# A change to a kernel

A Trainium2 kernel in raw Bass. Each change is traced through the code before it is run; then its result is given, and at the end why.

## The inputs

From the reference program:

~~~python
kernel_name = 'mk_metaformer_d4_conv_nhwc256_r4_afb31f'
~~~

The reference program's inputs, by name, type and shape:

~~~text
x: float32 [16, 16, 16, 64]
L0_conv_w1: float32 [64]
L0_conv_b1: float32 [1]
L0_conv_w2: float32 [64]
L0_conv_b2: float32 [1]
L0_conv_w3: float32 [64]
L0_conv_b3: float32 [1]
L0_ffn_attention_mask: float32 [8, 1, 1, 1024]
L0_ffn_wr: float32 [64, 1]
L0_ffn_br: float32 [1]
L0_ffn_w1: float32 [64, 256]
L0_ffn_b1: float32 [256]
L0_ffn_w2: float32 [256, 64]
L0_ffn_b2: float32 [64]
L1_conv_om_kernel: float32 [3, 3, 64, 27]
L1_conv_om_bias: float32 [27]
L1_conv_kernel: float32 [576, 64]
L1_conv_bias: float32 [64]
L1_ffn_gate_w: float32 [64, 8]
L1_ffn_gate_b: float32 [8]
L1_ffn_W1: float32 [8, 64, 128]
L1_ffn_b1: float32 [8, 128]
L1_ffn_W2: float32 [8, 128, 64]
L1_ffn_b2: float32 [8, 64]
L2_conv_W: float32 [64, 64]
L2_ffn_router_w: float32 [8, 64]
L2_ffn_w1: float32 [8, 64, 64]
L2_ffn_b1: float32 [8, 64]
L2_ffn_w2: float32 [8, 64, 64]
L2_ffn_b2: float32 [8, 64]
L3_conv_w: float32 [64, 64, 3, 3]
L3_conv_b: float32 [64]
L3_conv_u1: complex64 [64, 1, 1, 1]
L3_conv_u2: complex64 [1, 64, 1, 1]
L3_conv_u3: complex64 [1, 1, 3, 1]
L3_ffn_Wr: float32 [64, 8]
L3_ffn_br: float32 [8]
L3_ffn_ln_g: float32 [8, 64]
L3_ffn_ln_b: float32 [8, 64]
L3_ffn_W1: float32 [8, 64, 256]
L3_ffn_b1: float32 [8, 256]
L3_ffn_W2: float32 [8, 256, 64]
L3_ffn_b2: float32 [8, 64]
~~~

## The kernel

This version passes the check below. Parts that the changes do not touch are left out, as marked.

~~~python
from contextlib import ExitStack
import concourse.bass as bass
from concourse import mybir
F32 = mybir.dt.float32
F32R = mybir.dt.float32r
BF16 = mybir.dt.bfloat16
I32 = mybir.dt.int32
ALU = mybir.AluOpType
ACT = mybir.ActivationFunctionType
AX = mybir.AxisListType
P = 128
C = 64
IMG = 16
NT = 4
BLK = NT * P
PIX = IMG * IMG
E = 8
# ... lines 18 to 26 left out
MOE = {3: 8, 5: 4, 7: 16}
CHUNK0 = {1: 0, 3: 16, 5: 80, 7: 112}
MOE0 = {3: 0, 5: 8, 7: 16}
PAIRS = E // 2
PAIR0 = {3: 0, 5: 32, 7: 64}
STEP0 = {0: 0, 1: 4, 2: 8, 5: 16}
CREDIT = 2
PAIR_CREDIT = 4
def units_of(s):
    if s == 5:
        return [(c,) for c in range(MOE[s])]
    return [(c, c + 1) for c in range(0, MOE[s], 2)]
# ... lines 39 to 45 left out
def metaformer(nc, a, out):
    ctx = ExitStack()
    with ctx:
        def sb(name, shape, dt=F32):
            return ctx.enter_context(nc.sbuf_tensor(name, shape, dt))
        def sem(name):
            return ctx.enter_context(nc.semaphore(name))
        banks = ctx.enter_context(nc.psum_tensor("banks", [P, 8, 512], F32))
        bank = [banks[:, i, :] for i in range(8)]
# ... lines 55 to 57 left out
        VT = [sb(f"VT{u}", [C, BLK]) for u in range(2)]
        VS = [sb(f"VS{u}", [P, BLK], F32R) for u in range(2)]
# ... lines 60 to 81 left out
        before = sb("before", [P, 2, PIX])
# ... lines 83 to 100 left out
        Ex = view(scratch, 4 * BLK, (NT, PIX))
# ... lines 102 to 110 left out
        wrow = sb("wrow", [P, BLK])
# ... lines 112 to 116 left out
        tmp = sb("tmp", [P, NT, C])
        OMK = view(scratch, 0, (TAPS, 3 * TAPS))
        OMK_hi = sb("OMK_hi", [P, TAPS, 3 * TAPS], F32R)
        OMK_lo = sb("OMK_lo", [P, TAPS, 3 * TAPS], F32R)
        omb = sb("omb", [3 * TAPS, 1])
        omt = sb("omt", [3 * TAPS, BLK])
        KC = view(scratch, 256, (TAPS, C))
        KC_hi = sb("KC_hi", [P, TAPS * C], F32R)
        KC_lo = sb("KC_lo", [P, TAPS * C], F32R)
        kcb = sb("kcb", [P, 1])
        emask = sb("emask", [P, NT, TAPS])
        mask = sb("mask", [P, NT, TAPS])
        hats = sb("hats", [P, 2, NT * TAPS, IMG])
        rest = sb("rest", [P, 2, NT * TAPS, IMG])
        offs = sb("offs", [P, NT, 2 * TAPS])
        HB = [sb(f"HB{u}", [P, NT * TAPS, HAT], BF16) for u in range(2)]
        HT = sb("HT", [HAT, 2, 2, BLK], BF16)
        XR = sb("XR", [P, 3, BLK])
        S = view(scratch, 0, (3, 2, BLK))
        Z = [view(region, u * NT * TAPS * C, (NT, TAPS * C)) for u in range(2)]
        Wg = {3: sb("Wg3", [P, E]), 5: sb("Wg5", [P, E]), 7: sb("Wg7", [C, E])}
        bg = {3: sb("bg3", [P, E]), 7: sb("bg7", [P, E])}
        W1 = {1: view(region, 0, (2, P)), 3: view(region, 256, (E, P)), 5: view(region, 1280, (E // 2, P)),
              7: view(region, 1792, (2 * E, P))}
        W1_hi = {s: sb(f"W1_hi{s}", [P, W1[s].shape[1], P], F32R) for s in W1}
        W1_lo = {s: sb(f"W1_lo{s}", [P, W1[s].shape[1], P], F32R) for s in W1}
        W2 = {3: sb("W2_3", [P, E, C]), 5: sb("W2_5", [P, E // 2, 2 * C]), 7: sb("W2_7", [P, 2 * E, C])}
        b1 = {3: sb("b1_3", [P, E]), 5: sb("b1_5", [P, E // 2]), 7: sb("b1_7", [P, 2 * E])}
        b2 = {3: sb("b2_3", [P, PAIRS]), 5: sb("b2_5", [P, PAIRS]), 7: sb("b2_7", [P, PAIRS])}
        wgrow = sb("wgrow", [E, C])
        lng = sb("lng", [E, 2, C])
        lngT = sb("lngT", [P, 2, E])
        hid = view(scratch, 0, (4, BLK))
        lg = sb("lg", [P, NT, E])
        ex = sb("ex", [P, NT, E])
        mx = sb("mx", [P, NT])
        sc = sb("sc", [P, NT, E])
        oh1 = sb("oh1", [P, NT, E])
        oh2 = sb("oh2", [P, NT, E])
        l2 = sb("l2", [P, NT, E])
        zz = sb("zz", [P, NT])
        m2 = sb("m2", [P, NT])
        ex2 = sb("ex2", [P, NT])
        cwf = sb("cwf", [P, NT, E])
        cw = [sb(f"cw{u}", [P, NT, 2 * E], F32R) for u in range(2)]
        cwT = sb("cwT", [2 * E, BLK], F32R)
# ... lines 163 to 168 stand in the diff
        inv2 = [sb(f"inv2{u}", [P, NT]) for u in range(2)]
        relu = [view(region, 2 * BLK * u, (2, BLK)) for u in range(2)]
        sim = [view(region, 2 * BLK * (2 + u), (2, BLK)) for u in range(2)]
        tval = [sb(f"tval{u}", [P, NT, C]) for u in range(2)]
        Ko = sb("Ko", [C, C, TAPS])
        Ki = sb("Ki", [C, TAPS, C])
        Ki_hi = sb("Ki_hi", [P, TAPS, C], F32R)
        Ki_lo = sb("Ki_lo", [P, TAPS, C], F32R)
        c6b = sb("c6b", [P, C])
        ct = sb("ct", [C, BLK])
        ubc = sb("ubc", [P, 3, 2])
        va = sb("va", [C, 2])
        vb = sb("vb", [C, 2])
        vc = sb("vc", [P, 2, 3])
        dc = sb("dc", [P, 2, 2, 3])
        qv = sb("qv", [P, 2, TAPS])
        T1 = sb("T1", [C, 2, TAPS])
        U = sb("U", [C, 3, TAPS])
        msum = sb("msum", [P, 2 * TAPS + 4])
        Mm = sb("Mm", [P, 2, TAPS])
        cp = sb("cp", [P, 2, 2, TAPS])
        cs = sb("cs", [P, 2, TAPS])
        cs3 = sb("cs3", [P, 2, 3])
        sqv = sb("sqv", [P, 2, 2, 3])
        sq3 = sb("sq3", [P, 2, 3])
        bsq = sb("bsq", [C, 2])
        asq = sb("asq", [C, 2])
        au = sb("au", [C, 2])
        nsq = sb("nsq", [P, 4])
        nrm = sb("nrm", [P, 4])
        half = sb("half", [P, 4])
        minus1 = sb("minus1", [P, 1])
        scl = sb("scl", [P, 12])
        invsig = sb("invsig", [P, 1])
        x_loaded = sem("x_loaded")
        first_loaded = sem("first_loaded")
        w_loaded = sem("w_loaded")
        w2_zeroed = sem("w2_zeroed")
        vec_step = sem("vec_step")
        pool_step = sem("pool_step")
        consts_ready = sem("consts_ready")
        set_pe = sem("set_pe")
        set_vec = sem("set_vec")
        var_ready = sem("var_ready")
        rstd_ready = sem("rstd_ready")
        v_ready = sem("v_ready")
        v_turned = sem("v_turned")
        vt_ready = sem("vt_ready")
        var2_ready = sem("var2_ready")
        rstd2_ready = sem("rstd2_ready")
        xn_ready = sem("xn_ready")
        xn_turned = sem("xn_turned")
        xt_ready = sem("xt_ready")
        hi_ready = sem("hi_ready")
        vp_ready = sem("vp_ready")
        omt_psum = sem("omt_psum")
        omt_ready = sem("omt_ready")
        yt_ready = sem("yt_ready")
        y_turned = sem("y_turned")
        block_done = sem("block_done")
        a_rows = sem("a_rows")
        a_bias = sem("a_bias")
        a_exp = sem("a_exp")
        a_feat = sem("a_feat")
        a_gate = sem("a_gate")
        b_row = sem("b_row")
        h_psum = sem("h_psum")
        h_ready = sem("h_ready")
        l2_done = sem("l2_done")
        y_ready = sem("y_ready")
        logits_ready = sem("logits_ready")
        lg_ready = sem("lg_ready")
        ex_ready = sem("ex_ready")
        cw_ready = sem("cw_ready")
        cw_turned = sem("cw_turned")
        cwt_ready = sem("cwt_ready")
        wide_psum = sem("wide_psum")
# ... lines 246 to 251 stand in the diff
        dist_ready = sem("dist_ready")
        dist_abs = sem("dist_abs")
        hat_made = sem("hat_made")
        hb_ready = sem("hb_ready")
        hb_done = sem("hb_done")
        z_psum = sem("z_psum")
        z_copied = sem("z_copied")
        ht_psum = sem("ht_psum")
        ht_ready = sem("ht_ready")
        xr_psum = sem("xr_psum")
        xr_ready = sem("xr_ready")
        yr_psum = sem("yr_psum")
        s_ready = sem("s_ready")
        s_used = sem("s_used")
        e_psum = sem("e_psum")
        t_psum = sem("t_psum")
        relu_ready = sem("relu_ready")
        sim_ready = sem("sim_ready")
        tval_ready = sem("tval_ready")
        ch_req = sem("ch_req")
        ch_pe = sem("ch_pe")
        ch_act = sem("ch_act")
        sig_ready = sem("sig_ready")
        stored = sem("stored")
        x_v = a["x"].rearrange("b h w c -> (b h w) c").rearrange("(t p) c -> p t c", p=P)
        out_v = out.rearrange("b h w c -> (b h w) c").rearrange("(t p) c -> p t c", p=P)
        def row(ap):
            return ap.rearrange("(o n) -> o n", o=1)
        def col(ap):
            return ap.rearrange("(n o) -> n o", o=1)
        def bcast(ap, n):
            return row(ap).to_broadcast([n, ap.shape[0]])
        first_loads = [
            (gbias[:, 0:1], bcast(a["L0_conv_b1"], P)), (gbias[:, 1:2], bcast(a["L0_conv_b2"], P)),
            (gbias[:, 2:3], bcast(a["L0_conv_b3"], P)), (gbias[:, 3:4], bcast(a["L0_ffn_br"], P)),
            (Ko[:], a["L3_conv_w"].rearrange("o i h w -> o i (h w)")),
            (va[:], a["u1"]), (vb[:], a["u2"]),
            (ubc[:].rearrange("p h r -> p (h r)"), bcast(a["u3"].rearrange("h r -> (h r)"), P)),
        ]
        loads = [
            (W2b[:], a["L0_ffn_w2"].rearrange("(n p) c -> p n c", p=P)),
            (b1b[:], a["L0_ffn_b1"].rearrange("(n p) -> p n", p=P)), (b2b[:], row(a["L0_ffn_b2"])),
            (omb[:], col(a["L1_conv_om_bias"])),
            (bg[3][:], bcast(a["L1_ffn_gate_b"], P)),
            (W2[3][:], a["L1_ffn_W2"].rearrange("e h c -> h e c")),
            (b1[3][:], a["L1_ffn_b1"].rearrange("e h -> h e")),
# ... lines 298 to 339 left out
        def turned_hats(j):
            return bank[7][0:HAT, j * BLK // 2:(j + 1) * BLK // 2].bitcast(BF16)
# ... lines 342 to 357 left out
        def _(pool):
            steps = [0]
            def link(ins):
                steps[0] += 1
                ins.then_inc(pool_step, 1)
                pool.wait_ge(pool_step, steps[0])
# ... lines 364 to 479 left out
                add(nsq[:, 2:4], sums[:, :, 0], sums[:, :, 1])
                link(pool.tensor_tensor(nrm[:], nsq[:], half[:], ALU.pow))
                inverse(0, nrm[:, 0:1], None)
                inverse(1, nrm[:, 1:2], factor(0))
                mul(factor(3), factor(0), factor(1))
                mul(factor(4), factor(3), factor(0))
                inverse(5, nrm[:, 2:3], factor(4))
                mul(factor(6), factor(4), factor(5))
                mul(factor(7), factor(4), factor(6))
                inverse(8, nrm[:, 3:4], factor(7))
                mul(factor(9), factor(7), factor(8))
                mul(factor(10), factor(9), factor(6))
                pool.tensor_scalar(Mm[:].rearrange("p r k -> p (r k)"), msum[:, 0:2 * TAPS], factor(10), None, ALU.mult)
                pool.tensor_scalar(vc[:, 0], dc[:, 1, 0], factor(3), None, ALU.mult)
                pool.tensor_scalar(vc[:, 1], dc[:, 1, 1], factor(3), -1.0, ALU.mult, ALU.mult)
                link(pool.tensor_scalar(va[:], au[:], scl[0:C, 9:10], None, ALU.mult))
                pool.nop().then_inc(ch_req, 1)
            def rewind():
                pool.sem_clear(pool_step)
                steps[0] = 0
            pool.wait_ge(first_loaded, 16 * (2 + len(first_loads)))
            link(pool.tensor_scalar(vb[:, 1:2], vb[:, 1:2], -1.0, None, ALU.mult))
            link(pool.tensor_copy(vc[:], ubc[:].rearrange("p h r -> p r h")))
            pool.nop().then_inc(ch_req, 1)
            pool.wait_ge(ch_act, 2)
            link(pool.tensor_copy(Mm[:].rearrange("p r k -> p (r k)"), msum[:, 0:2 * TAPS]))
            rewind()
            def sigma():
                d_step()
                squares(1)
                link(pool.tensor_tensor(nrm[:, 0:1], nsq[:, 0:1], half[:, 0:1], ALU.pow))
                link(pool.tensor_scalar(factor(0), nrm[:, 0:1], 1e-12, None, ALU.add))
                link(pool.tensor_tensor(factor(1), nsq[:, 0:1], minus1[:], ALU.pow))
                pool.tensor_tensor(invsig[:], factor(0), factor(1), ALU.mult).then_inc(sig_ready, 1)
            def prep(b, s):
                if s == 8:
                    return
                pool.wait_ge(var_ready, b + (NB * s + 1))
                pool.tensor_tensor(rstd[:], vareps[:], neghalf[:], ALU.pow).then_inc(rstd_ready, 1)
                if s == 7:
                    pool.wait_ge(var2_ready, b + 1)
                    pool.tensor_tensor(rstd[:], vareps[:], neghalf[:], ALU.pow).then_inc(rstd2_ready, 1)
            def powers(m, s):
                pool.wait_ge(lg_ready, m + 1)
                if s == 3:
                    pool.tensor_tensor(ex[:].rearrange("p t e -> p (t e)"), euler[:],
# ... lines 526 to 531 stand in the diff
                    first_half = step is not None and (u == 0 or s == 2)
                    second_half = step is not None and (u == 1 or s == 2)
                    if s not in MOE and first_half:
                        seg1(step)
                    if s in (0, 1) and second_half:
                        seg3(step)
                    if u == 0:
                        prep(i * 2 + 2 - wrap, s_next)
                    elif not wrap:
                        prep(i * 2 + 3, s)
                    if s in MOE and first_half:
                        seg1(step)
                    if s in MOE and (u == 0 or not wrap):
# ... lines 545 to 555 stand in the diff
                prep(1, s)
                if s == 0:
                    front()
                    rewind()
                if s in MOE:
# ... lines 561 to 566 stand in the diff
            def copy_turned(dst, ready):
                for h in range(2):
                    ins = act.activation(dst.rearrange("c (m h n) -> c m h n", m=2, h=2)[:, :, h, :],
                                         bank[6][h * C:(h + 1) * C, 0:2 * P].rearrange("c (m n) -> c m n", m=2), ACT.Copy)
                ins.then_inc(ready, 1)
            def pad(b, s, u):
                act.wait_ge(vt_ready, b + (NB * s + 1))
                act.activation(VP[u][:, :, 1:IMG + 1, 1:IMG + 1],
                               VS[u][:].rearrange("c (m y x) -> c m y x", m=2, y=IMG), ACT.Copy).then_inc(vp_ready, 1)
            def prep_router(b, s, u):
                act.wait_ge(v_turned, b + (NB * s + 1 + CREDIT))
                if s in (4, 7):
                    copy_turned(VT[u][:], vt_ready)
            def prep(b, s, u, padded=True, routed=False):
                if not routed:
                    prep_router(b, s, u)
                if s == 7:
                    act.wait_ge(xn_turned, b + 1)
                if s in SPLIT0:
                    copy_turned(VS[u][0:C], hi_ready)
                if s in PADDED and padded:
                    pad(b, s, u)
            def slot1(n):
                act.wait_ge(ch_pe, n * 3 + 3)
                act.activation(T1[:], bank[6][0:C, 256:256 + 2 * TAPS].rearrange("p (k r) -> p r k", r=2),
                               ACT.Copy).then_inc(ch_act, 1)
            def slot2(n):
                act.wait_ge(ch_pe, n * 3 + 4)
                v = bank[6][0:C, 256:256 + 2 * TAPS].rearrange("p (k r) -> p r k", r=2)
                act.activation(U[:, 0, :], v[:, 1, :], ACT.Copy, scale=-1.0)
                act.activation(U[:, 1:3, :], v, ACT.Copy).then_inc(ch_act, 1)
            def slot3(n):
                act.wait_ge(ch_pe, n * 3 + 5)
                act.activation(msum[:], bank[6][:, 280:280 + 2 * TAPS + 4], ACT.Copy).then_inc(ch_act, 1)
            def prep_ahead(i, u, s, s_next, wrap):
                if u == 0 and s_next < 8:
                    prep(i * 2 + 2 - wrap, s_next, 0)
                elif u == 1 and not wrap:
                    prep(i * 2 + 3, s, 1)
            def gate_stage(i, s, s_next, wrap):
                for u in range(2):
                    b = i * 2 + u
                    act.wait_ge(a_bias, b + 1)
                    for t in range(NT):
                        ins = act.activation(Ex[:, t, :], bank[2 * u][:, (t // 2) * PIX:(t // 2 + 1) * PIX], ACT.Exp,
                                             bias=ebias[:, t:t + 1], scale=x1[:, t:t + 1],
# ... lines 613 to 620 left out
            def hidden(i, u, s, c, func, bias):
                per = 2 if s == 1 else MOE[s]
# ... lines 623 to 657 left out
            def ht_out(g, slot, taps):
                act.wait_ge(ht_psum, g + 1)
                act.activation(HT[:, slot, 0:taps, :].rearrange("r k n -> r (k n)"),
                               bank[7][0:HAT, 0:taps * BLK // 2].bitcast(BF16), ACT.Copy).then_inc(ht_ready, 1)
# ... lines 662 to 681 left out
            def deform_stage(i, s, s_next, wrap):
                for u in range(2):
# ... lines 684 to 706 left out
                    elif not wrap:
# ... lines 708 to 729 left out
            def gelus(i, u, s, unit):
                per = MOE[s]
# ... lines 732 to 740 left out
            def wide_out(p, j):
                act.wait_ge(wide_psum, p + 1)
                act.wait_ge(pair_used, p + 1)
                act.activation(cwide[:, j, :], bank[4][:, :], ACT.Copy).then_inc(wide_copied, 1)
            def expert_start(s):
                gelus(0, 0, s, units_of(s)[0])
                prep(1, s, 1)
                cw_out(MOE0[s])
            def expert_stage(i, s, s_next, wrap):
                units = units_of(s)
                for u in range(2):
                    m = i * 2 + (MOE0[s] + u)
                    p = i * (2 * PAIRS) + (PAIR0[s] + u * PAIRS)
                    more = u == 0 or not wrap
                    for q, unit in enumerate(units):
# ... lines 756 to 760 left out
                        elif more:
# ... lines 762 to 766 left out
                        if s == 7 and more and not (wrap and u == 0) and q == 5:
                            prep_router(i * 2 + (u + 2), s, u)
                    if u == 0 and s_next < 8:
                        prep(i * 2 + 2 - wrap, s_next, 0, routed=(s == 7))
                    elif u == 1 and not wrap:
                        prep(i * 2 + 3, s, 1, routed=(s == 7))
                    if more:
                        cw_out(m + 1)
            def similarities(m, u):
                for j in range(2):
                    act.wait_ge(e_psum, m + (j + 1))
                    act.activation(relu[u][:, j, :], bank[2 * u + j][:, :], ACT.Relu).then_inc(relu_ready, 1)
                act.wait_ge(relu_ready, m + 2)
                act.activation(sim[u].rearrange("p m n -> p (m n)"), relu[u].rearrange("p m n -> p (m n)"),
                               ACT.Square).then_inc(sim_ready, 1)
            def attention_stage(i, s, s_next, wrap):
                for u in range(2):
                    if u == 0 or not wrap:
                        similarities(i * 4 + 2 * (u + 1), 1 - u)
                    prep_ahead(i, u, s, s_next, wrap)
            def conv_stage(i, s, s_next, wrap):
                for u in range(2):
                    prep_ahead(i, u, s, s_next, wrap)
            act.preload_act_table(ACT.Exp)
            slot2(-1)
            act.wait_ge(ch_pe, 2)
            act.activation(msum[:, 0:2 * TAPS], bank[6][:, 280:280 + 2 * TAPS], ACT.Copy).then_inc(ch_act, 1)
            prep(0, 0, 0)
            prep(1, 0, 1)
            trips(act, 0, gate_stage)
            act.preload_act_table(ACT.Gelu_apprx_tanh)
            prep(1, 1, 1)
            trips(act, 1, topk_stage)
            act.preload_act_table(ACT.Exp)
            deform_start(2)
            trips(act, 2, deform_stage)
            act.preload_act_table(ACT.Gelu)
            for s, stage in enumerate((expert_stage, attention_stage, expert_stage, conv_stage, expert_stage), 3):
                if s in MOE:
                    expert_start(s)
                else:
                    prep(1, s, 1)
                if s == 4:
                    similarities(0, 0)
                trips(act, s, stage)
        @block.tensor
# ... lines 813 to 818 stand in the diff
            for k in range(TAPS):
                ins = pe.transpose(bank[k // 8][0:C, (k % 8) * C:(k % 8 + 1) * C], Ko[:, :, k], ident[0:C, 0:C])
            ins.then_inc(set_pe, 1)
            def later_weights():
                pe.wait_ge(w_loaded, 16 * len(loads))
                pe.transpose(bank[2][0:C, 0:E], wgrow[:], ident[0:E, 0:E])
                for j in range(2):
                    ins = pe.transpose(bank[2][0:C, E * (j + 1):E * (j + 2)], lng[:, j, :], ident[0:E, 0:E])
                ins.then_inc(set_pe, 1)
                pe.wait_ge(set_vec, 2)
                for c in range(MOE[7]):
                    ins = pe.matmul(bank[3][:, c:c + 1], W1[7][0:C, c, :], lngT[0:C, 1, c // 2:c // 2 + 1],
                                    start=True, stop=True)
                ins.then_inc(set_pe, 1)
                pe.wait_ge(set_vec, 3)
            def times(weights, vec):
                for k in range(TAPS):
                    ins = pe.matmul(bank[6][0:C, 256 + 2 * k:258 + 2 * k], weights(k), vec[:], start=True, stop=True)
                ins.then_inc(ch_pe, 1)
            def contract(vec):
                m = bank[6][:, 280:280 + 2 * TAPS]
                pe.matmul(m, vec[:, 0:1].to_broadcast([C, P]), U[:, 0:2, :].rearrange("p r k -> p (r k)"),
                          start=True, stop=False)
                pe.matmul(m, vec[:, 1:2].to_broadcast([C, P]), U[:, 1:3, :].rearrange("p r k -> p (r k)"),
                          start=False, stop=True).then_inc(ch_pe, 1)
            def slot1(n):
                pe.wait_ge(ch_req, n * 3 + 1)
                pe.matmul(bank[6][:, 276:277], ones[0:C, 0:P], ones[0:C, 0:1], start=True, stop=True)
                times(lambda k: Ko[:, :, k], va)
            def slot2(n):
                pe.wait_ge(ch_act, n * 3 + 3)
                pe.wait_ge(ch_req, n * 3 + 2)
                pe.matmul(bank[6][:, 298:300], ones[0:C, 0:P], bsq[:], start=True, stop=True)
                times(lambda k: Ki[:, k, :], vb)
            def slot3(n):
                pe.wait_ge(ch_act, n * 3 + 4)
                pe.wait_ge(ch_req, n * 3 + 3)
                pe.matmul(bank[6][:, 300:302], ones[0:C, 0:P], asq[:], start=True, stop=True)
                contract(au)
            pe.wait_ge(set_vec, 1)
            pe.wait_ge(ch_req, 1)
            times(lambda k: Ki[:, k, :], vb)
            pe.wait_ge(ch_act, 1)
            contract(va)
            pe.wait_ge(ch_act, 2)
            def turn_v(b, s, u):
# ... lines 865 to 884 left out
            def prep_ahead(part, i, u, s, s_next, wrap):
                if u == 0 and s_next < 8:
                    part(i * 2 + 2 - wrap, s_next, 0)
                elif u == 1 and not wrap:
# ... lines 889 to 1007 left out
            def deform_stage(i, s, s_next, wrap):
                for u in range(2):
# ... lines 1010 to 1020 left out
                    def tap(k):
# ... lines 1022 to 1026 left out
                        elif k % 2:
                            pe.wait_ge(s_ready, n + (k - 1 + 1 + 3))
                        elif k == 2:
# ... lines 1030 to 1066 left out
                    elif not wrap:
# ... lines 1068 to 1098 left out
                    if not wrap:
                        pe.wait_ge(vp_ready, b + 3)
                        pe.wait_ge(z_copied, z + NT)
                        offsets(u)
                        pe.wait_ge(omt_ready, b + 3)
                    pe.wait_ge(yt_ready, b + 1)
                    turn_output(bank[1][:, PIX:2 * PIX])
                    if not wrap:
                        turn_offsets()
            def logits(m, s, u):
                for t in range(NT):
                    v = VT[u][:, t * P:(t + 1) * P] if s == 7 else tokens(u, t)
                    ins = pe.matmul(bank[7][:, E * t:E * (t + 1)], v, Wg[s][:], start=True, stop=True)
                ins.then_inc(logits_ready, 1)
            def first(i, u, s, unit):
                per = MOE[s]
                for c in unit:
                    n = i * (2 * per) + (CHUNK0[s] + u * per + c)
                    w = weight_of(s, c)
                    pe.wait_ge(h_ready, n + 1)
                    exact(bank[c % 2][:, :], W1_hi[s][:, w, :], W1_lo[s][:, w, :], u % 2).then_inc(h_psum, 1)
            def second(i, u, s, q):
                per, units = MOE[s], units_of(s)
                unit = units[q]
                j = pair_of(s, unit[0])
                p = i * (2 * PAIRS) + (PAIR0[s] + u * PAIRS + j)
                opens = q == 0 or pair_of(s, units[q - 1][0]) != j
                closes = q + 1 == len(units) or pair_of(s, units[q + 1][0]) != j
                pe.wait_ge(h_ready, i * (2 * per) + (CHUNK0[s] + u * per + unit[-1] + 1 + CREDIT))
                if opens:
                    pe.wait_ge(pair_used, p + (PAIR_CREDIT - 1))
                for c in unit:
                    w = weight_of(s, c)
                    h = c % 2
                    y = bank[2 + j % 2][:, :] if s == 5 else bank[2 + j % 2][h * C:(h + 1) * C, :]
                    ins = pe.matmul(y, W2[s][:, w, :], hid[:, c % 4, :], start=opens, stop=closes, skip_group_check=True)
                    ins.then_inc(l2_done, 1)
            def turn_cw(m, p, u):
                pe.wait_ge(cw_ready, m + 1)
                pe.wait_ge(wide_copied, p + 1)
                for t in range(NT):
                    ins = pe.transpose(bank[4][0:2 * E, t * P:(t + 1) * P], cw[u][:, t, :].bitcast(F32), ident[:])
                ins.then_inc(cw_turned, 1)
            def widen(m, p, j):
                if j == 0:
                    pe.wait_ge(cwt_ready, m + 1)
# ... lines 1145 to 1157 stand in the diff
                    pe.wait_ge(xt_ready, 1)
                else:
                    pe.wait_ge(vt_ready, NB * s + 1)
                first(0, 0, s, units_of(s)[0])
                pe.wait_ge(vt_ready, NB * s + 1)
                logits(MOE0[s], s, 0)
                prep(1, s, 1)
                turn_cw(MOE0[s], PAIR0[s], 0)
            def expert_stage(i, s, s_next, wrap):
                units = units_of(s)
                for u in range(2):
                    b = i * 2 + u
                    m = b + MOE0[s]
                    p = i * (2 * PAIRS) + (PAIR0[s] + u * PAIRS)
                    more = u == 0 or not wrap
                    for q, unit in enumerate(units):
                        j = pair_of(s, unit[0])
                        if q == 0 or pair_of(s, units[q - 1][0]) != j:
                            widen(m, p + j, j)
                        if q + 1 < len(units):
                            first(i, u, s, units[q + 1])
                        elif more:
                            if s == 7:
                                pe.wait_ge(xt_ready, b + 2)
                            first(i, u + 1, s, units[0])
                        if q == 0 and more:
                            pe.wait_ge(vt_ready, b + (NB * s + 2))
                            pe.wait_ge(lg_ready, m + 1)
                            logits(m + 1, s, 1 - u)
                        second(i, u, s, q)
                        if s in STEP0 and q == 0:
                            if not more:
                                pe.wait_ge(vt_ready, NB * (s + 1) + 1)
                            (slot1 if u == 0 else slot3)(i + STEP0[s])
                        if s in STEP0 and u == 0 and q == 2:
                            slot2(i + STEP0[s])
                        if s == 7 and q == 5:
                            prep_ahead(turn_v, i, u, s, s_next, wrap)
                    if s in STEP0:
                        pe.wait_ge(ch_act, i * 3 + (3 * STEP0[s] + (4 if u == 0 else 5)))
                    if s != 7:
                        prep_ahead(turn_v, i, u, s, s_next, wrap)
# ... lines 1200 to 1206 stand in the diff
                                    start=True, stop=True)
                ins.then_inc(t_psum, 1)
                for t in range(NT):
                    m = t // 2
                    ins = pe.matmul(bank[2 * u + m][:, (t % 2) * PIX:(t % 2 + 1) * PIX], VT[u][:, t * P:(t + 1) * P],
                                    VT[u][:, m * PIX:(m + 1) * PIX], start=True, stop=True)
                    if t % 2:
                        ins.then_inc(e_psum, 1)
            def attention_start(s):
                attention_products(0)
                prep(1, s, 1)
            def attention_stage(i, s, s_next, wrap):
                for u in range(2):
                    b = i * 2 + u
                    if u == 0 or not wrap:
                        pe.wait_ge(vt_ready, b + (NB * s + 2))
                        pe.wait_ge(tval_ready, b + 1)
                        pe.wait_ge(relu_ready, i * 4 + (2 * u + 2))
                        attention_products(1 - u)
                    pe.wait_ge(block_done, b + (NB * s + 1))
                    pe.wait_ge(sim_ready, b + 1)
                    pe.wait_ge(tval_ready, b + 1)
                    for t in range(NT):
                        m = t // 2
                        for j in range(2):
                            o = j * PIX + (t % 2) * P
                            ins = pe.matmul(bank[4 + u][:, t * C:(t + 1) * C], sim[u][:, m, o:o + P], tval[u][:, 2 * m + j, :],
                                            start=(j == 0), stop=(j == 1))
                    ins.then_inc(y_ready, 1)
                    prep_ahead(prep, i, u, s, s_next, wrap)
            def conv_stage(i, s, s_next, wrap):
                for u in range(2):
                    b = i * 2 + u
                    pe.wait_ge(vp_ready, b + (NB + 1))
                    pe.wait_ge(block_done, b + (NB * s + 1))
                    for k in range(TAPS):
                        for j, kernel in enumerate((Ki_hi, Ki_lo)):
                            ins = pe.matmul(bank[4 + u][0:C, :], kernel[:, k, :], window(u, slice(0, 2), k),
                                            start=(k == 0 and j == 0), stop=(k == TAPS - 1 and j == 1))
                    ins.then_inc(y_ready, 1)
                    prep_ahead(prep, i, u, s, s_next, wrap)
                    pe.wait_ge(yt_ready, b + (NB + 1))
                    pe.matmul(bank[2 + u][:, PIX:PIX + 1], ones[0:C, 0:P], ones[0:C, 0:1], start=True, stop=True)
                    for t in range(NT):
                        ins = pe.transpose(bank[2 + u][:, t * C:(t + 1) * C], ct[:, t * P:(t + 1) * P], ident[0:C, 0:C])
                    ins.then_inc(y_turned, 1)
            prep(0, 0, 0)
            for s, stage in enumerate((gate_stage, topk_stage, deform_stage, expert_stage, attention_stage,
# ... lines 1255 to 1259 left out
                elif s in MOE:
                    expert_start(s)
                elif s == 0:
                    gate_start(s)
                elif s == 4:
# ... lines 1265 to 1271 left out
        def _(vec):
# ... lines 1273 to 1278 left out
            def link(ins):
                mark(ins)
                settle()
            def rewind():
                if steps[0]:
                    settle()
                vec.sem_clear(vec_step)
                steps[0] = 0
            vec.sem_inc(block_done, CREDIT)
            vec.sem_inc(h_ready, CREDIT)
            vec.sem_inc(pair_used, PAIR_CREDIT)
            vec.sem_inc(wide_copied, 1)
            vec.sem_inc(s_ready, 3)
# ... lines 1292 to 1297 left out
            mark(vec.tensor_tensor(fold[:], ident[:, 0:C], ident[:, C:P], ALU.add))
# ... lines 1299 to 1311 left out
            rewind()
            def later_weights():
# ... lines 1314 to 1334 left out
                mark(vec.tensor_tensor(b1[7][:], b1[7][:], bank[3][:, 0:MOE[7]], ALU.add))
# ... lines 1336 to 1342 left out
                rewind()
# ... lines 1344 to 1380 left out
            def ahead(part, i, u, s, s_next, wrap):
                if u == 0 and s_next < 8:
                    b, s2 = i * 2 + 2 - wrap, s_next
                elif u == 1 and not wrap:
# ... lines 1385 to 1393 left out
            def gate_stage(i, s, s_next, wrap):
                for u in range(2):
# ... lines 1396 to 1431 left out
                    rewind()
            def topk_stage(i, s, s_next, wrap):
                for u in range(2):
# ... lines 1435 to 1462 left out
                    rewind()
# ... lines 1464 to 1495 left out
            def products(n, k, p):
# ... lines 1497 to 1499 left out
                xr = XR[:, k % 3, :].rearrange("p (o n) -> p o n", o=1).to_broadcast([P, 2, BLK])
                vec.tensor_tensor(S[:, k % 3], pair(p), xr, ALU.mult).then_inc(s_ready, 1)
            def deform_start(s):
# ... lines 1503 to 1510 left out
                rewind()
            def deform_stage(i, s, s_next, wrap):
                for u in range(2):
# ... lines 1514 to 1548 left out
                    rewind()
# ... lines 1550 to 1573 left out
                link(vec.tensor_tensor(oh2[:], sc[:], wide(mx[:]), ALU.is_equal))
            def weigh(m, s, u):
                vec.wait_ge(ex_ready, m + 1)
                if s == 3:
                    mark(vec.tensor_reduce(zz[:], ex[:], AX.X, ALU.add))
                    link(vec.tensor_tensor(oh1[:], oh1[:], oh2[:], ALU.add))
                    mark(vec.reciprocal(zz[:], zz[:]))
                    link(vec.tensor_tensor(oh1[:], oh1[:], ex[:], ALU.mult))
                else:
                    mark(vec.tensor_scalar(zz[:], ex2[:], 1.0, None, ALU.add))
                    link(vec.tensor_tensor(oh2[:], oh2[:], wide(ex2[:]), ALU.mult))
                    mark(vec.reciprocal(zz[:], zz[:]))
                    link(vec.tensor_tensor(oh1[:], oh1[:], oh2[:], ALU.add))
                link(vec.tensor_tensor(cwf[:], oh1[:], wide(zz[:]), ALU.mult))
                link(vec.tensor_copy(cw[u][:, :, 0:E], cwf[:]))
                vec.tensor_tensor(cw[u][:, :, E:2 * E], cwf[:], cw[u][:, :, 0:E].bitcast(F32), ALU.subtract).then_inc(cw_ready, 1)
            def weight(i, j, s, u):
                per = MOE[s]
                last = max(c for c in range(per) if pair_of(s, c) == j)
                p = i * (2 * PAIRS) + (PAIR0[s] + u * PAIRS + j)
                vec.wait_ge(l2_done, i * (2 * per) + (CHUNK0[s] + u * per + last + 1 + 4))
                vec.wait_ge(wide_copied, p + 2)
                vec.scalar_tensor_tensor(weighted[:, u, j, :], bank[2 + j % 2][:, :], b2[s][:, j:j + 1], cwide[:, j, :],
                                         ALU.add, ALU.mult).then_inc(pair_used, 1)
            def expert_start(s):
                prep_stats(1, s)
                choose(MOE0[s], s)
                prep_norm(1, s, 1)
                weigh(MOE0[s], s, 0)
                prep_split(1, s, 1)
                rewind()
            def expert_stage(i, s, s_next, wrap):
                for u in range(2):
                    b = i * 2 + u
                    m = b + MOE0[s]
                    more = u == 0 or not wrap
                    ahead(prep_stats, i, u, s, s_next, wrap)
                    weight(i, 0, s, u)
                    if more:
                        choose(m + 1, s)
                    if s == 5:
                        link(vec.tensor_tensor(xblock(b), xblock(b), V[u][:], ALU.add))
                    weight(i, 1, s, u)
                    ahead(prep_norm, i, u, s, s_next, wrap)
                    weight(i, 2, s, u)
                    if more:
# ... lines 1620 to 1626 stand in the diff
                    vec.wait_ge(block_done, b + (NB * s + 1 + CREDIT))
            def attention_values(b, u):
                link(vec.tensor_tensor(tmp[:], V[u][:], V[u][:], ALU.mult))
                link(vec.tensor_reduce(ssq[:], tmp[:], AX.X, ALU.add))
                link(vec.tensor_scalar(ssq[:], ssq[:], 1e-12, None, ALU.max))
                link(vec.reciprocal(inv2[u][:], ssq[:]))
                vec.wait_ge(t_psum, b + 1)
                vec.tensor_tensor(tval[u][:], bank[7][:, 256:512].rearrange("p (t c) -> p t c", t=NT), scale_of(u),
                                  ALU.mult).then_inc(tval_ready, 1)
            def scale_of(u):
                return inv2[u][:].rearrange("p (t o) -> p t o", o=1).to_broadcast([P, NT, C])
            def attention_stage(i, s, s_next, wrap):
                for u in range(2):
                    b = i * 2 + u
                    ahead(prep_stats, i, u, s, s_next, wrap)
                    if u == 0 or not wrap:
                        attention_values(b + 1, 1 - u)
                    ahead(prep_norm, i, u, s, s_next, wrap)
                    vec.wait_ge(y_ready, b + 1)
                    link(vec.tensor_tensor(tmp[:], bank[4 + u][:, 0:256].rearrange("p (t c) -> p t c", t=NT), scale_of(u), ALU.mult))
                    vec.tensor_tensor(xblock(b), xblock(b), tmp[:], ALU.add).then_inc(block_done, 1)
                    ahead(prep_split, i, u, s, s_next, wrap)
                    rewind()
                    vec.wait_ge(block_done, b + (NB * s + 1 + CREDIT))
            def conv_stage(i, s, s_next, wrap):
                for u in range(2):
                    b = i * 2 + u
                    ahead(prep_stats, i, u, s, s_next, wrap)
                    link(vec.tensor_tensor(tmp[:], xblock(b), c6b[:].rearrange("p (o c) -> p o c", o=1).to_broadcast([P, NT, C]),
                                           ALU.add))
                    ahead(prep_norm, i, u, s, s_next, wrap)
                    ahead(prep_split, i, u, s, s_next, wrap)
                    vec.wait_ge(y_ready, b + (NB + 1))
                    vec.tensor_copy(ct[:], bank[4 + u][0:C, :]).then_inc(yt_ready, 1)
                    vec.wait_ge(sig_ready, 1)
                    vec.wait_ge(y_turned, b + (NB + 1))
                    vec.scalar_tensor_tensor(xblock(b), bank[2 + u][:, 0:PIX].rearrange("p (t c) -> p t c", t=NT),
                                             invsig[:, 0:1], tmp[:], ALU.mult, ALU.add).then_inc(block_done, 1)
                    rewind()
                    vec.wait_ge(block_done, b + (NB * s + 1 + CREDIT))
            prep_stats(0, 0)
            prep_norm(0, 0, 0)
            prep_split(0, 0, 0)
            rewind()
            for s, stage in enumerate((gate_stage, topk_stage, deform_stage, expert_stage, attention_stage,
                                       expert_stage, conv_stage, expert_stage)):
                if s == 2:
                    deform_start(s)
                elif s in MOE:
                    expert_start(s)
                else:
# ... lines 1678 to 1684 left out
                    rewind()
# ... lines 1686 to 1708 left out
~~~

## The check

Each version is built for the chip and then run in the instruction-level simulator with its race detector on. The run must end, and the outputs must be finite and agree with the reference within bounds. A version can fail by a data race, a semaphore race, a deadlock, NaN or inf, wrong values, a read of memory that it has not written, or a refusal by the build. The simulator fills memory that was never written with NaN and refuses most reads of bytes that still belong to an earlier tile.

## Change 1, to the kernel above

~~~diff
--- before.py
+++ after.py
@@ -163,6 +163,7 @@
         select = sb("select", [2 * E, PAIRS, P], F32R)
         cwide = sb("cwide", [P, PAIRS, BLK])
         weighted = sb("weighted", [P, 2, PAIRS, BLK])
+        summed = sb("summed", [P, 2, BLK])
         fold = sb("fold", [P, C])
         We = sb("We", [C, C])
         ssq = sb("ssq", [P, NT])
@@ -246,6 +247,7 @@
         wide_copied = sem("wide_copied")
         pair_used = sem("pair_used")
         out_psum = sem("out_psum")
+        sum_ready = sem("sum_ready")
         om_ready = sem("om_ready")
         emask_ready = sem("emask_ready")
         hat_ready = sem("hat_ready")
@@ -526,6 +528,15 @@
                                        lg[:].rearrange("p t e -> p (t e)"), ALU.pow).then_inc(ex_ready, 1)
                 else:
                     pool.tensor_tensor(ex2[:], euler[:, 0:NT], m2[:], ALU.pow).then_inc(ex_ready, 1)
+            def sum_pairs(i, s, u):
+                p = i * (2 * PAIRS) + (PAIR0[s] + u * PAIRS + PAIR_CREDIT)
+                m = i * 2 + (MOE0[s] + u)
+                for h in range(2):
+                    pool.wait_ge(pair_used, p + 2 * (h + 1))
+                    if h == 0:
+                        pool.wait_ge(out_psum, m + 1)
+                    link(pool.tensor_tensor(summed[:, h], weighted[:, u, 2 * h, :], weighted[:, u, 2 * h + 1, :], ALU.add))
+                pool.tensor_tensor(summed[:, 0], summed[:, 0], summed[:, 1], ALU.add).then_inc(sum_ready, 1)
             def body(i, s, s_next, wrap):
                 for u in range(2):
                     step = None if s not in STEP0 else i * 2 + (STEP0[s] + u) if s == 2 else i + STEP0[s]
@@ -545,11 +556,15 @@
                         powers(i * 2 + (MOE0[s] + u + 1), s)
                     if first_half:
                         seg2(step)
+                    if s in MOE:
+                        sum_pairs(i, s, u)
                     if s not in (0, 1) and second_half:
                         seg3(step)
                     if second_half:
                         if not (s == 5 and wrap):
                             front()
+                        rewind()
+                    elif s in (3, 7):
                         rewind()
             prep(0, 0)
             for s in range(8):
@@ -561,6 +576,7 @@
                     powers(MOE0[s], s)
                 if s == 6:
                     sigma()
+                    rewind()
                 trips(pool, s, body)
         @block.scalar
         def _(act):
@@ -813,6 +829,7 @@
         def _(pe):
             pe.sem_inc(v_turned, CREDIT)
             pe.sem_inc(l2_done, 4)
+            pe.sem_inc(out_psum, 1)
             pe.sem_inc(s_used, 3)
             pe.wait_ge(consts_ready, 2)
             pe.wait_ge(first_loaded, 16 * (2 + len(first_loads)))
@@ -1145,13 +1162,12 @@
                 else:
                     pe.wait_ge(wide_copied, p + 1)
                 pe.matmul(bank[4][:, :], select[:, j, :], cwT[:], start=True, stop=True).then_inc(wide_psum, 1)
-            def turn_back(b, p, s, u):
-                pe.wait_ge(pair_used, p + (PAIRS + PAIR_CREDIT))
+            def turn_back(b, m, s, u):
+                pe.wait_ge(sum_ready, m + 1)
                 pe.wait_ge(block_done, b + (NB * s + CREDIT))
                 for t in range(NT):
-                    for j in range(PAIRS):
-                        ins = pe.matmul(bank[5][:, t * C:(t + 1) * C], weighted[:, u, j, t * P:(t + 1) * P], fold[:],
-                                        start=(j == 0), stop=(j == PAIRS - 1))
+                    ins = pe.matmul(bank[5][:, t * C:(t + 1) * C], summed[:, 0, t * P:(t + 1) * P], fold[:],
+                                    start=True, stop=True)
                 ins.then_inc(out_psum, 1)
             def expert_start(s):
                 if s == 7:
@@ -1200,7 +1216,7 @@
                     prep_ahead(turn_xn, i, u, s, s_next, wrap)
                     if more:
                         turn_cw(m + 1, p + PAIRS, 1 - u)
-                    turn_back(b, p, s, u)
+                    turn_back(b, m, s, u)
             def attention_products(u):
                 for t in range(NT):
                     ins = pe.matmul(bank[7][:, 256 + t * C:256 + (t + 1) * C], VT[u][:, t * P:(t + 1) * P], We[:],
@@ -1620,7 +1636,7 @@
                         weigh(m + 1, s, 1 - u)
                     weight(i, 3, s, u)
                     ahead(prep_split, i, u, s, s_next, wrap)
-                    vec.wait_ge(out_psum, m + 1)
+                    vec.wait_ge(out_psum, m + 2)
                     vec.tensor_tensor(xblock(b), xblock(b), bank[5][:, 0:NT * C].rearrange("p (t c) -> p t c", t=NT),
                                       ALU.add).then_inc(block_done, 1)
                     rewind()
~~~

### Trace

1. The hunks in diff order:
- Adds `summed` [P, 2, BLK] F32 in SBUF, 2·512·4 = 4096 bytes per partition.
- Adds the semaphore `sum_ready`.
- Adds Pool `sum_pairs`: reads `weighted[:, u, 0..3]`, writes `summed`, waits on `pair_used` and `out_psum`, and increments `pool_step` and `sum_ready`.
- Pool `body` calls it after `seg2`; a `rewind()` is added for s in (3, 7).
- A `rewind()` follows `sigma()`.
- PE adds `sem_inc(out_psum, 1)`.
- `turn_back` takes m, waits on `sum_ready`, and issues one matmul per t from `summed[:, 0]` into bank 5.
- The call passes m.
- Vector waits for `out_psum` at m + 2.

2. `pair_used` values. Vector adds `PAIR_CREDIT` = 4, then each `weight` adds 1. In `sum_pairs`, p = 8i + PAIR0[s] + 4u + 4.
- For s=3, i=0, u=0, the waits are 6 and 8: pairs 0 and 1, then pairs 2 and 3.
- For u=1, they are 10 and 12.
- PAIR0[5] = 32 is 8 blocks of 4 pairs, so s=5, i=0, u=0 waits for 38 and 40. The middle trip i=2 of s=5, u=1 has p = 16+32+4+4 = 56 and waits for 58 and 60.
- The last block of s=7, i=3, u=1 has p = 24+64+4+4 = 96 and waits for 98 and 100. The total is 4 + 96 = 100, so the last count is met.

The increments ride on Vector instructions, whose queue the Trainium skill's PSUM page calls strict FIFO. The count therefore names the pairs.

3. `out_psum` values. The PE credit gives 1, and each `turn_back` adds 1. For block m, Pool waits for m+1 and Vector for m+2.
- Block m=0: Pool passes on the credit alone, and Vector needs 2, which is the credit plus turn_back 0.
- Block m=9 (s=5, i=0, u=1): Pool needs 10, the credit plus turn_backs 0 to 8.
- Last block, m=23: Vector needs 25 = 1 + 24.

Could a matmul increment stand in for the credit? The `sem_inc` stands at the head of the PE stream, ahead of the stream's waits, and turn_back 0 needs a `sum_ready` that Pool gives only after passing its own wait for 1. The credit precedes the matmul increments.

4. Could Pool overwrite `summed[:, 0]` while PE still loads it? The write at h=0 comes after `pool.wait_ge(out_psum, m + 1)`. That increment is attached to the last matmul of the previous `turn_back`, and the skill's TensorE page has matmuls complete in program order. Reading is over by then.

`summed[:, 1]` is last read by Pool's unlinked final add of the previous block. That add increments `sum_ready`, PE waits for it, and `out_psum` m+1 follows from that. The same wait orders both halves.

5. Within one `sum_pairs`, Pool to Pool. Both half sums go through `link`, which increments `pool_step` and waits for it. The final add therefore starts after both outputs have landed, and its in-place output has the same access pattern as its first input. The skill says consecutive Pool instructions are no barrier between Q7 cores; the waits supply one, and every operand here stays on its own partitions anyway.

6. Could Vector overwrite `weighted[:, u]` while Pool reads it? The next writer of the same u is two blocks later. Between them Vector passes `out_psum` m+2, which follows turn_back m, which follows `sum_ready` m+1, which follows the Pool reads. The removed PE wait on `pair_used` p+8 is replaced through Pool, which waits for the same number p+PAIRS+PAIR_CREDIT.

7. `pool_step` across the trips: does the traced count agree with the machine on a repeated body?
- s=2 takes `second_half` at each u and rewinds.
- s=3 and s=7 have no step, so `second_half` is False and the new `elif` rewinds after 2 links.
- s=5, u=0 carries the `seg1`, `seg2` and `sum_pairs` links into u=1, where `second_half` is True and `rewind()` runs also when wrap skips `front()`.
- `sigma` links would leave a count before s=7; the added rewind clears it.

Each `sem_clear` comes after a wait for the last linked increment, and the unlinked final add increments only `sum_ready`. No clear races.

8. Deadlock: does Pool reach `sum_pairs` without needing what follows it? Pool order at u is `prep`, (`seg1`), `powers(m+1)`, (`seg2`), `sum_pairs`. Vector order is prep_stats, weight 0, choose, weight 1, prep_norm, weight 2, weigh, weight 3, split, then the wait for `out_psum`. prep_norm and weigh use `rstd_ready` and `ex_ready`, which Pool gives before `sum_pairs`. So weight 3 is reached, then Pool sums, PE turns back, and Vector adds.

At s=5, u=0, `seg2` stands ahead of the sum. PE itself waits for `ch_act` of slot 2 before its `turn_back`, with slots 1 and 2 issued at q=0 and q=2, so that chain has no use for the sum. At u=1, `seg3` comes after the sum, while slot 3 is requested by the earlier `seg2`. In the wrap, PE's wait for `vt_ready` of stage 6 at u=1 needs Pool's `prep` of u=0, already issued. The bodies of `seg1`, `seg2` and `front` are left out; the printed order closes no cycle.

9. Bank 5. `wait_ge(block_done, b + (NB*s + CREDIT))` remains, so Vector's previous read is done before PE writes. Each t writes its own 64 columns, 256 in all, with `start=True` and no accumulation across matmuls. A start on t=1 clears bits, not t=0's data.

10. Values and legality. lhsT is [128, 128] fp32 and rhs `fold` is [128, 64], giving [128, 64]. Summing the pairs before the fold is the same linear sum in another fp32 order: (w0+w1)+(w2+w3). GpSimd touches only SBUF, and `fold` has its producer as before. PE reads `summed` only after `sum_ready` m+1, so each byte read has been written.

11. Space: 4 KiB more per partition. The total cannot be formed because allocations are left out; the printed ones show no refusal.

12. Weighing. The riskiest new access is the reuse of the single `summed[:, 0]` at h=0, closed by `pool.wait_ge(out_psum, m + 1)` with the PE credit and the shifted Vector wait. The step count is closed by the added rewinds. What remains open is the unseen space total and the left-out segment code. The forecast is that the version passes.

Verdict before the run: it passes the check (chance of passing: 88 in 100).

### Result

The version passed the check. It also gave the right result on a Trainium2 chip.

## Why change 1 passed

A near version failed with a data race:

~~~text
RaceCondition: Single-core race (core 0)
READ(summed) without proper synchronization with prior op WRITE(summed) which is Pool instruction #1021, but this READ is only synchronized with Pool instructions through #1020.
Prior Instruction I-1303 :  PL TensorTensor wait:S[out_psum]>=R[Pool_tmp_1287] out=[dt.float32@summed_set:[[1024, 128], [1, 512]]] in=[dt.float32@weighted_set:[[4096, 128], [1, 512]], dt.float32@weighted_set+512:[[4096, 128], [1, 512]]] op=AluOpType.add  update:S[pool_step]++1
[cut]
~~~

From that version to this one:

~~~diff
--- before.py
+++ after.py
@@ -535,5 +535,5 @@
                     pool.wait_ge(pair_used, p + 2 * (h + 1))
                     if h == 0:
-                        pool.wait_ge(out_psum, m)
+                        pool.wait_ge(out_psum, m + 1)
                     link(pool.tensor_tensor(summed[:, h], weighted[:, u, 2 * h, :], weighted[:, u, 2 * h + 1, :], ALU.add))
                 pool.tensor_tensor(summed[:, 0], summed[:, 0], summed[:, 1], ALU.add).then_inc(sum_ready, 1)
@@ -565,4 +565,6 @@
                             front()
                         rewind()
+                    elif s in (3, 7):
+                        rewind()
             prep(0, 0)
             for s in range(8):
@@ -575,4 +577,5 @@
                 if s == 6:
                     sigma()
+                    rewind()
                 trips(pool, s, body)
         @block.scalar
@@ -827,4 +830,5 @@
             pe.sem_inc(v_turned, CREDIT)
             pe.sem_inc(l2_done, 4)
+            pe.sem_inc(out_psum, 1)
             pe.sem_inc(s_used, 3)
             pe.wait_ge(consts_ready, 2)
@@ -1633,5 +1637,5 @@
                     weight(i, 3, s, u)
                     ahead(prep_split, i, u, s, s_next, wrap)
-                    vec.wait_ge(out_psum, m + 1)
+                    vec.wait_ge(out_psum, m + 2)
                     vec.tensor_tensor(xblock(b), xblock(b), bank[5][:, 0:NT * C].rearrange("p (t c) -> p t c", t=NT),
                                       ALU.add).then_inc(block_done, 1)
~~~

The easiest place to break is Pool reading its own half sums. `pool.tensor_tensor(summed[:, 0], summed[:, 0], summed[:, 1], ALU.add)` is safe only if the `pool_step` waits issued by `link` mean the current block.

The skill's GPSIMD page says consecutive Pool instructions are no barrier. `link` waits for a Python count, `steps[0]`, but the body's indices are registers at run time (the message shows `R[Pool_tmp_1287]`), so the body is a loop with fixed counts. Without a clear, stage 3 counts 1, 2 at u=0 and 3, 4 at u=1. The next trip starts with the semaphore at 4, and all four waits pass at once.

`elif s in (3, 7):` with `rewind()` restores the count to 0 after every block. The `rewind()` after `sigma()` makes stage 7 start at 0 too; with only the in-loop clear, the u=0 waits would have been built with sigma's count on top, which the first trip meets but a later trip of the loop, starting from 0, would not reach (not run).

The near version lacks both. Its message names the h=0 add writing `summed`, with `update:S[pool_step]++1`, as unordered with a read synchronised only through the preceding Pool instruction. The reader is cut off; likely it is the final add.

The `out_psum` waits shift by one together with the credit, so they ask for the same `turn_back` as before.

The trace in hindsight. The forecast was right. Step 7 decided it: it asked whether the traced count agrees on a repeated body, and closed that with the two added rewinds. Step 5 depends on it, since its waits order the half sums only while the count is fresh. Step 7 rests partly on left-out lines (the trip helper, `front` and the segments), and step 8 on the unseen segment bodies and `prep_norm`; "slot 3 is requested by the earlier `seg2`" is a guess. The pass settles, for the checked run, the open space total of step 11 and the open order of step 8; the chip run separately gave the right result.

To carry over. When linked Pool instructions with build-time wait counts are added to a loop body, check that every path through the body clears the semaphore before the next trip, and that the count is also 0 on entry to the loop.
